# A change to a kernel

A Trainium2 kernel in Tile for eight cores. Each change is traced through the code before it is run; then its result is given, and at the end why.

## The inputs

From the reference program:

~~~python
kernel_name = 'mk_conv_seq_d2_conv_nhwc512_r4_9a4b52'
~~~

The reference program's inputs, by name, type and shape, before any split over the cores:

~~~text
x: bfloat16 [8, 56, 56, 128]
L0_conv_mlp_h1_w: bfloat16 [896, 448]
L0_conv_mlp_w1_w: bfloat16 [896, 448]
L0_conv_mlp_c_w: bfloat16 [128, 128]
L0_conv_reweight_h_w: bfloat16 [128, 128]
L0_conv_reweight_w_w: bfloat16 [128, 128]
L0_conv_param_h: bfloat16 [1, 448]
L0_conv_param_w: bfloat16 [1, 448]
L1_conv_wq: bfloat16 [128, 128]
L1_conv_bq: bfloat16 [128]
L1_conv_wk: bfloat16 [128, 128]
L1_conv_bk: bfloat16 [128]
L1_conv_wv: bfloat16 [128, 128]
L1_conv_bv: bfloat16 [128]
L1_conv_wo: bfloat16 [128, 128]
L1_conv_bo: bfloat16 [128]
L1_conv_ln_gamma: bfloat16 [128]
L1_conv_ln_beta: bfloat16 [128]
L1_conv_spatial_bias: bfloat16 [59, 59]
~~~

## The kernel

This version passes the check below.

~~~python
import numpy as np
import ml_dtypes
import concourse.bass as bass
import concourse.tile as tile
from concourse import mybir
from contextlib import ExitStack
BF = mybir.dt.bfloat16
F16 = mybir.dt.float16
F32 = mybir.dt.float32
ACTF = mybir.ActivationFunctionType
ALU = mybir.AluOpType
PSUM = bass.MemoryType.PSUM
ENG = mybir.EngineType
H = 56
W = 56
C = 128
NG = 8
NF = 112
TOK = H * W
QC = 448
NCHUNK = TOK // QC
def input_shard_spec():
    return {"x": (("core_a", "core_b", "hbm"), None, None, None)}
def _constants():
    t = np.arange(448)
    ke = np.arange(226, 449, 2)
    ko = np.arange(225, 449, 2)
    cst = np.zeros((512, 4, NF), np.float64)
    for grp, ks in ((0, ke), (2, ko)):
        ang = 2 * np.pi * ((np.outer(t, ks)) % 896) / 896.0
        cst[:448, grp, :] = np.cos(ang)
        cst[:448, grp + 1, :] = -np.sin(ang)
    cst = cst.reshape(4, 128, 4, NF).transpose(1, 0, 2, 3)
    n = np.arange(448)
    dst = np.zeros((NF, 4, 448), np.float64)
    for grp, ks in ((0, ke), (2, ko)):
        ang = 2 * np.pi * ((np.outer(ks, 2 * n)) % 896) / 896.0
        wgt = np.where(ks == 448, 0.5, 1.0)[:, None]
        dst[:, grp, :] = -wgt * np.cos(ang)
        dst[:, grp + 1, :] = wgt * np.sin(ang)
    sel = np.zeros((128, 2, 56), np.float64)
    for hh in range(2):
        for w in range(56):
            sel[hh * 64 + w, hh, w] = 1.0
    b16 = ml_dtypes.bfloat16
    fold = np.concatenate([sel[:, 0] + sel[:, 1], sel[:, 0] - sel[:, 1]], axis=1)
    ident = np.concatenate([sel[:, 0], sel[:, 1]], axis=1)
    eye = np.eye(128)
    s4 = np.zeros((128, 4))
    for i in range(4):
        s4[32 * i + 16, i] = 1.0
    hsel = np.zeros((128, 32))
    for i in range(4):
        hsel[32 * i : 32 * i + 16, i] = 1.0
    small = np.concatenate([fold, ident, eye, s4, hsel], axis=1)
    return (
        np.ascontiguousarray(cst.reshape(128, -1)).astype(np.float16),
        dst.reshape(NF, -1).astype(np.float16),
        small.astype(b16),
    )
NT = ((0, 128), (128, 96), (224, 128), (352, 96))
def kernel(tc, ins, outs):
    nc = tc.nc
    with ExitStack() as st:
        _body(tc, nc, ins, outs[0], st)
def _body(tc, nc, ins, out, st):
    cst_np, dst_np, small_np = _constants()
    cst_d = nc.inline_tensor(cst_np, name="dft_fwd")
    dst_d = nc.inline_tensor(dst_np, name="dft_inv")
    small_d = nc.inline_tensor(small_np, name="sel_small")
    x = ins["x"]
    xt = x.tensor if isinstance(x, bass.AP) else x
    x_off = x.offset if isinstance(x, bass.AP) else 0
    def xap(off, dims):
        return bass.AP(xt, x_off + off, dims)
    keep = st.enter_context(tc.tile_pool(name="keep", bufs=1))
    RS = W * C
    small = keep.tile([128, 388], BF, name="small")
    fold = small[:, 0:112]
    ident = small[:, 112:224]
    eye = small[:, 224:352]
    s4 = small[:, 352:356]
    hsel = small[:, 356:388]
    qT = [keep.tile([128, TOK], BF, name=f"qT{g}") for g in range(2)]
    kT = [keep.tile([128, TOK], BF, name=f"kT{g}") for g in range(2)]
    vA = keep.tile([128, 24, 8, 32], BF, name="vA")
    vH = keep.tile([128, 2, 8, 32], BF, name="vH")
    x1T = keep.tile([128, TOK], BF, name="x1T")
    x1k = keep.tile([128, TOK], BF, name="x1k")
    EA = keep.tile([128, 104, 88], BF, name="EA")
    EB = keep.tile([128, 104, 56], BF, name="EB")
    EH = keep.tile([128, 56, 56], BF, name="EH")
    woP = keep.tile([128, 2, 128], BF, name="woP")
    gam = keep.tile([112, 128], BF, name="gam")
    bet = keep.tile([112, 128], BF, name="bet")
    bvb = keep.tile([128, 128], BF, name="bvb")
    rows = keep.tile([1, 128], BF, name="rows")
    ones = keep.tile([1, 448], BF, name="ones")
    frow = keep.tile([1, 128], BF, name="frow")
    lim = keep.tile([1, 2], F32, name="lim")
    nmax = keep.tile([128, 8], F32, name="nmax")
    flag = keep.tile([128, 1], mybir.dt.int32, name="flag")
    wqk = keep.tile([128, 2, 2, 4, 32], BF, name="wqk")
    wqkv = keep.tile([128, 3, 128], BF, name="wqkv")
    bcol = keep.tile([128, 2], F32, name="bcol")
    neghalf = keep.tile([112, 4], F32, name="neghalf")
    pro = ExitStack()
    l0 = pro.enter_context(tc.tile_pool(name="l0", bufs=1))
    l0w = pro.enter_context(tc.tile_pool(name="l0w", bufs=2))
    ps = pro.enter_context(tc.tile_pool(name="psp", bufs=8, space=PSUM))
    def bank(dt=F32, shape=(128, 512)):
        return ps.tile(list(shape), dt, name="bank", tag="bank")
    X = [l0.tile([128, 28, C], BF, name=f"X{b}") for b in range(2)]
    par = l0.tile([1, 2, 448], BF, name="par")
    cst = l0.tile([128, 4, 4, NF], F16, name="cst")
    dst = l0.tile([NF, 4, 448], F16, name="dst")
    mlp = [l0.tile([128, 7, 448], BF, name=f"mlp{b}", tag=f"mt{b}") for b in range(2)]
    wsm = l0.tile([128, 3, 128], BF, name="wsm")
    brow = l0.tile([1, 128], BF, name="brow")
    mlp_names = ("L0_conv_mlp_h1_w", "L0_conv_mlp_w1_w")
    def mlp_load(eng, b):
        eng.dma_start(out=mlp[b][:], in_=ins[mlp_names[b]][:, :].rearrange("(a p) i -> p a i", p=128))
    sb = ins["L1_conv_spatial_bias"]
    nc.sync.dma_start(out=X[0][0:64], in_=xap(0, [[C, 64], [RS, 28], [1, C]]))
    nc.scalar.dma_start(out=X[0][64:120], in_=xap(28 * RS, [[C, 56], [RS, 28], [1, C]]))
    nc.gpsimd.dma_start(out=X[0][120:128], in_=xap(0, [[C, 8], [RS, 28], [1, C]]))
    nc.gpsimd.dma_start(out=small[:], in_=small_d[:, :])
    nc.sync.dma_start(
        out=frow[:, 0:59], in_=sb[:, 0:1].rearrange("a b -> b a"), allow_slow_non_contiguous=True
    )
    nc.sync.dma_start(out=X[1][0:56], in_=xap(0, [[RS, 56], [C, 28], [1, C]]))
    nc.scalar.dma_start(out=X[1][64:120], in_=xap(28 * C, [[RS, 56], [C, 28], [1, C]]))
    nc.gpsimd.dma_start(out=X[1][56:64], in_=xap(0, [[RS, 8], [C, 28], [1, C]]))
    nc.gpsimd.dma_start(out=X[1][120:128], in_=xap(0, [[RS, 8], [C, 28], [1, C]]))
    nc.scalar.dma_start(out=cst[:].rearrange("p a b c -> p (a b c)"), in_=cst_d[:, :])
    nc.gpsimd.dma_start(out=par[:, 0, :], in_=ins["L0_conv_param_h"][:, :])
    nc.gpsimd.dma_start(
        out=par[:, 1, :].rearrange("p (g h) -> p g h", g=8),
        in_=ins["L0_conv_param_w"][:, :].rearrange("p (h g) -> p g h", g=8),
        allow_slow_non_contiguous=True,
    )
    mlp_load(nc.scalar, 0)
    nc.scalar.dma_start(out=dst[:].rearrange("p a b -> p (a b)"), in_=dst_d[:, :])
    mlp_load(nc.scalar, 1)
    def build_tables(row, tag, pool):
        fe_d = nc.dram_tensor(f"fe_{tag}", [128], BF)
        f2_d = nc.dram_tensor(f"f2_{tag}", [127, 112], BF)
        nc.sync.dma_start(out=fe_d[:].unsqueeze(0), in_=row[:])
        f2 = pool.tile([64, 112], BF, name="f2")
        nc.sync.dma_start(out=f2[:, 55:112], in_=bass.AP(fe_d, 0, [[1, 64], [1, 57]]))
        nc.vector.tensor_copy(f2[:, 0:55], f2[:, 110:55:-1])
        nc.sync.dma_start(out=bass.AP(f2_d, 63 * 112, [[112, 64], [1, 112]]), in_=f2[:])
        nc.sync.dma_start(
            out=bass.AP(f2_d, 62 * 112, [[56, 2], [-112, 63], [1, 56]]),
            in_=bass.AP(f2_d, 64 * 112, [[56, 2], [112, 63], [1, 56]]),
        )
        def f2ap(x0, y0, dims):
            return bass.AP(f2_d, (63 + x0) * 112 + 55 + y0, dims)
        for a in range(8):
            nc.sync.dma_start(
                out=EA[16 * a : 16 * a + 16], in_=f2ap(-48 - a, -47, [[1, 16], [112, 104], [1, 88]])
            )
        for a in range(16):
            nc.sync.dma_start(
                out=EB[8 * a : 8 * a + 8], in_=f2ap(-48 - a, -55, [[1, 8], [112, 104], [1, 56]])
            )
        for a in range(16):
            off = -48 - a if a < 8 else -44 - (a - 8)
            nc.sync.dma_start(
                out=EH[8 * a : 8 * a + 8], in_=f2ap(off, -55, [[1, 8], [112, 56], [1, 56]])
            )
    fe = l0.tile([1, 128], BF, name="fe")
    nc.vector.tensor_copy(frow[:, 59:128], frow[:, 58:59].to_broadcast([1, 69]))
    nc.scalar.activation(fe[:], frow[:], ACTF.Exp)
    nc.vector.tensor_reduce(lim[:, 0:1], frow[:], axis=mybir.AxisListType.X, op=ALU.max, apply_absolute_value=True)
    nc.vector.tensor_scalar(lim[:, 0:1], lim[:, 0:1], -3.9, 3.9 * 75.0, op0=ALU.mult, op1=ALU.add)
    nc.vector.tensor_scalar_max(lim[:, 0:1], lim[:, 0:1], 0.0)
    nc.vector.tensor_tensor(lim[:, 1:2], lim[:, 0:1], lim[:, 0:1], op=ALU.mult)
    build_tables(fe, "exp", l0)
    for i, nm in enumerate(("L0_conv_reweight_h_w", "L0_conv_reweight_w_w", "L0_conv_mlp_c_w")):
        nc.gpsimd.dma_start(out=wsm[:, i, :], in_=ins[nm][:, :])
    for i, nm in enumerate(("L1_conv_wq", "L1_conv_wk", "L1_conv_wv")):
        nc.gpsimd.dma_start(out=wqkv[:, i, :], in_=ins[nm][:, :])
    nc.gpsimd.dma_start(out=brow[:], in_=ins["L1_conv_bq"][:].unsqueeze(0))
    nc.gpsimd.dma_start(out=rows[:], in_=ins["L1_conv_bo"][:].unsqueeze(0))
    nc.gpsimd.dma_start(out=bvb[:], in_=ins["L1_conv_bv"][:].partition_broadcast(128))
    nc.gpsimd.dma_start(out=gam[:], in_=ins["L1_conv_ln_gamma"][:].partition_broadcast(112))
    nc.gpsimd.dma_start(out=bet[:], in_=ins["L1_conv_ln_beta"][:].partition_broadcast(112))
    nc.gpsimd.memset(ones[:], 1.0)
    nc.gpsimd.memset(neghalf[:], -0.5)
    nc.gpsimd.memset(wqk[:], 0.0)
    nc.gpsimd.memset(woP[:], 0.0)
    for g in range(2):
        for i in range(4):
            r0 = 64 * g + 16 * i
            nc.gpsimd.dma_start(
                out=woP[32 * i : 32 * i + 16, g, :], in_=ins["L1_conv_wo"][r0 : r0 + 16, :]
            )
    nc.gpsimd.memset(vA[:], 0.0)
    nc.gpsimd.memset(vH[:], 0.0)
    nc.gpsimd.memset(vA[:, :, :, 16:17], 1.0)
    nc.gpsimd.memset(vH[0:64, 0, :, 16:17], 1.0)
    nc.gpsimd.memset(vH[64:128, 1, :, 16:17], 1.0)
    flip = [0]
    def evac(o, i):
        flip[0] ^= 1
        if flip[0]:
            nc.vector.tensor_copy(o, i)
        else:
            nc.scalar.copy(o, i)
    Xg = [l0.tile([128, 8, 28 * 16], BF, name=f"Xg{b}") for b in range(2)]
    for b in range(2):
        for q in range(2):
            o = Xg[b][:, 4 * q : 4 * q + 4].rearrange("p g (j s) -> p g j s", s=16)
            i = X[b][:, :, 64 * q : 64 * q + 64].rearrange("p j (g s) -> p g j s", s=16)
            if q == 0:
                nc.vector.tensor_copy(o, i)
            else:
                nc.scalar.copy(o, i)
    tok = [None, None]
    U = [l0.tile([128, 4, 2, 448], F16, name=f"U{b}", tag=f"u{b}") for b in range(2)]
    rec = [l0.tile([128, 4, 512], BF, name=f"rec{b}") for b in range(2)]
    mlpT = [l0.tile([128, 4, 896], BF, name=f"mlpT{b}") for b in range(2)]
    hsb = [l0.tile([112, 4, 448], BF, name=f"hs{b}") for b in range(2)]
    abT = l0.tile([128, 2, 56], F32, name="abT")
    xT = l0.tile([128, TOK], BF, name="xT")
    thr = l0.tile([112, 2, 448], F32, name="thr")
    wT = l0.tile([128, 2, 128], BF, name="wT")
    wc = l0.tile([128, 128], F16, name="wc")
    for b in range(2):
        nc.gpsimd.memset(rec[b][:, :, 448:512], 0.0)
    def hview(ap, j):
        return ap.rearrange("p (hh j i w) -> p j i hh w", hh=2, j=7, i=4)[:, j]
    def wview(ap, j):
        return ap.rearrange("p (h ww j i) -> p j i ww h", ww=2, j=7, i=4)[:, j]
    def fold_in(b):
        for gh in range(2):
            for kt in range(4):
                rows_ = 128 if kt < 3 else 64
                p = bank()
                for gi in range(4):
                    nc.tensor.matmul(
                        p[:rows_, gi * 112 : gi * 112 + 112],
                        lhsT=Xg[b][:, 4 * gh + gi, 128 * kt : 128 * kt + rows_],
                        rhs=fold,
                        start=True,
                        stop=True,
                    )
                evac(
                    U[b][:rows_, kt].rearrange("p s (g w) -> p g s w", g=8)[:, 4 * gh : 4 * gh + 4],
                    p[:rows_, :448].rearrange("p (g s w) -> p g s w", g=4, s=2),
                )
    def thresholds():
        for b in range(2):
            p = bank()
            nc.tensor.matmul(p[:112, :448], lhsT=ones[:, 0:112], rhs=par[:, b, :], start=True, stop=True)
            nc.vector.tensor_scalar_max(thr[:, b, :], p[:112, :448], 0.0)
            nc.gpsimd.tensor_tensor(thr[:, b, :], thr[:, b, :], thr[:, b, :], op=ALU.mult)
    def small_weights():
        for i in range(2):
            p = bank(BF, (128, 128))
            nc.tensor.transpose(p[:], wsm[:, i, :], eye)
            evac(wT[:, i, :], p[:])
        p = bank()
        nc.tensor.matmul(p[:, :128], lhsT=wsm[:, 2, :], rhs=eye, start=True, stop=False)
        nc.tensor.matmul(p[:, :128], lhsT=eye, rhs=eye, start=False, stop=True)
        evac(wc[:], p[:, :128])
        brp = l0.tile([1, 2, 4, 32], BF, name="brp")
        nc.gpsimd.memset(brp[:], 0.0)
        nc.gpsimd.tensor_copy(brp[:, :, :, 0:16], brow[:].rearrange("p (g i d) -> p g i d", g=2, i=4))
        for i in range(2):
            nc.gpsimd.tensor_copy(
                wqk[:, i, :, :, 0:16], wqkv[:, i, :].rearrange("p (g i d) -> p g i d", g=2, i=4)
            )
        p = bank()
        for g in range(2):
            nc.tensor.matmul(
                p[:, g : g + 1],
                lhsT=brp[:, g].rearrange("p i d -> p (i d)"),
                rhs=ones[:, 0:1],
                start=True,
                stop=True,
            )
        nc.vector.tensor_copy(bcol[:], p[:, 0:2])
    def mlp_transpose(b):
        for nt, (n0, nn) in enumerate(NT):
            p = bank(BF, (128, 896))
            for ob in range(7):
                nc.tensor.transpose(
                    p[:nn, ob * 128 : ob * 128 + 128], mlp[b][:, ob, n0 : n0 + nn], eye
                )
            evac(mlpT[b][:nn, nt, :], p[:nn, :])
    def x_transpose():
        for j in range(7):
            p = bank()
            for i in range(4):
                nc.tensor.matmul(
                    p[:, i * 112 : i * 112 + 112], lhsT=X[0][:, 4 * j + i, :], rhs=ident, start=True, stop=True
                )
            evac(hview(xT[:], j), p[:, :448].rearrange("p (i hh w) -> p i hh w", i=4, hh=2))
    def spectrum(b):
        hs = hsb[b]
        for par_i in range(2):
            pr = bank()
            pi = bank()
            for ri, pp in enumerate((pr, pi)):
                for kt in range(4):
                    rows_ = 128 if kt < 3 else 64
                    nc.tensor.matmul(
                        pp[:112, :448],
                        lhsT=cst[:rows_, kt, 2 * par_i + ri, :],
                        rhs=U[b][:rows_, kt, par_i, :],
                        start=kt == 0,
                        stop=kt == 3,
                    )
            s0 = l0w.tile([112, 448], F32, name="s0", tag="s0")
            s1 = l0w.tile([112, 448], F32, name="s1", tag="s1")
            nc.scalar.activation(s0[:], pr[:112, :448], ACTF.Square)
            nc.scalar.activation(s1[:], pi[:112, :448], ACTF.Square)
            nc.vector.tensor_add(s0[:], s0[:], s1[:])
            nc.vector.tensor_tensor(s1[:], s0[:], thr[:, b, :], op=ALU.is_lt)
            for ri, pp in enumerate((pr, pi)):
                nc.vector.scalar_tensor_tensor(
                    hs[:, 2 * par_i + ri, :], pp[:112, :448], 1.0 / 448.0, s1[:], op0=ALU.mult, op1=ALU.mult
                )
    def inverse(b):
        for nt, (n0, nn) in enumerate(NT):
            p = bank()
            for grp in range(4):
                nc.tensor.matmul(
                    p[:nn, :448],
                    lhsT=dst[:, grp, n0 : n0 + nn],
                    rhs=hsb[b][:, grp, :],
                    start=grp == 0,
                    stop=False,
                )
            hh = nt // 2
            t0 = 2 * (n0 - 224 * hh)
            for g in range(8):
                nc.tensor.matmul(
                    p[:nn, g * 56 : g * 56 + 56],
                    lhsT=Xg[b][:, g, t0 : t0 + 2 * nn : 2],
                    rhs=ident[:, hh * 56 : hh * 56 + 56],
                    start=False,
                    stop=g == 7,
                )
            evac(rec[b][:nn, nt, 0:448], p[:nn, :448])
    def mix(b):
        tok[b] = l0.tile([128, 28, C], BF, name=f"tok{b}", tag=f"mt{b}")
        for g in range(8):
            p = bank()
            for nt, (n0, nn) in enumerate(NT):
                for hh in range(2):
                    nc.tensor.matmul(
                        p[64 * hh : 64 * hh + 64, :448],
                        lhsT=rec[b][:nn, nt, 56 * g : 56 * g + 64],
                        rhs=mlpT[b][:nn, nt, 448 * hh : 448 * hh + 448],
                        start=nt == 0,
                        stop=nt == 3,
                    )
            evac(tok[b][:, :, 16 * g : 16 * g + 16], p[:, :448].rearrange("p (j s) -> p j s", s=16))
    def means(b):
        pm = bank()
        k = 0
        for src in (X[b], tok[b]):
            for j in range(28):
                nc.tensor.matmul(pm[:, :56], lhsT=src[:, j, :], rhs=fold[:, 0:56], start=k == 0, stop=k == 55)
                k += 1
        mT = l0w.tile([128, 56], BF, name="mT", tag="mT")
        nc.scalar.mul(mT[:], pm[:, :56], 1.0 / 56.0)
        pa = bank()
        nc.tensor.matmul(pa[:, :56], lhsT=wT[:, b, :], rhs=mT[:], start=True, stop=True)
        nc.scalar.copy(abT[:, b, :], pa[:, :56])
    def pre_sum(b, j, view):
        p = bank()
        nc.tensor.matmul(p[:, :448], lhsT=wc[:], rhs=view(xT[:], j), start=True, stop=False)
        for i in range(4):
            nc.tensor.matmul(
                p[:, i * 112 : i * 112 + 112], lhsT=tok[b][:, 4 * j + i, :], rhs=ident, start=False, stop=i == 3
            )
        return p[:, :448].rearrange("p (i hh w) -> p i hh w", i=4, hh=2)
    fold_in(0)
    thresholds()
    fold_in(1)
    spectrum(0)
    mlp_transpose(0)
    spectrum(1)
    small_weights()
    inverse(0)
    x_transpose()
    mix(0)
    mlp_transpose(1)
    inverse(1)
    means(0)
    A = l0.tile([128, TOK], BF, name="A", tag="u0")
    tB = l0.tile([128, TOK], BF, name="tB", tag="u1")
    for j in range(7):
        nc.scalar.copy(hview(A[:], j), pre_sum(0, j, hview))
    mix(1)
    for j in range(7):
        src = pre_sum(1, j, wview)
        sc = abT[:, 0, :].rearrange("p (ww j i) -> p j i ww", ww=2, j=7)[:, j].unsqueeze(3).to_broadcast([128, 4, 2, 56])
        nc.vector.tensor_tensor(wview(tB[:], j), src, sc, op=ALU.mult)
    means(1)
    for j in range(7):
        sl = slice(j * QC, j * QC + QC)
        av = A[:, sl].rearrange("p (h w) -> p h w", h=8)
        nc.gpsimd.tensor_tensor(
            av, av, abT[:, 1, 8 * j : 8 * j + 8].unsqueeze(2).to_broadcast([128, 8, 56]), op=ALU.mult
        )
        nc.vector.tensor_add(x1T[:, sl], A[:, sl], tB[:, sl])
        xv = x1T[:, sl].rearrange("p (a w) -> p a w", a=8)
        nc.vector.tensor_copy(
            x1k[:, 384 * j : 384 * j + 384].rearrange("p (t a b) -> p a t b", t=3, a=8),
            xv[:, :, 0:48].rearrange("p a (t b) -> p a t b", t=3)[:, :, :, ::-1],
        )
        nc.scalar.copy(
            x1k[:, 2688 + 64 * j : 2752 + 64 * j].rearrange("p (a b) -> p a b", a=8), xv[:, :, 48:56][:, :, ::-1]
        )
    def make_k(pb, j, g):
        sl = slice(j * QC, j * QC + QC)
        p = pb()
        nc.tensor.matmul(
            p[:, :448], lhsT=wqk[:, 1, g].rearrange("p i d -> p (i d)"), rhs=x1k[:, sl], start=True, stop=True
        )
        nc.vector.tensor_copy(kT[g][:, sl], p[:, :448])
    def make_q(pb, j, g):
        sl = slice(j * QC, j * QC + QC)
        p = pb()
        nc.tensor.matmul(
            p[:, :448], lhsT=wqk[:, 0, g].rearrange("p i d -> p (i d)"), rhs=x1T[:, sl], start=True, stop=True
        )
        nc.vector.tensor_scalar_add(qT[g][:, sl], p[:, :448], bcol[:, g : g + 1])
    def make_v(pb, t0):
        p = pb()
        for i in range(4):
            kt = t0 + i
            nc.tensor.matmul(
                p[:, i * 128 : i * 128 + 128],
                lhsT=x1k[:, 128 * kt : 128 * kt + 128],
                rhs=wqkv[:, 2, :],
                start=True,
                stop=True,
            )
        nc.vector.tensor_tensor(
            vA[:, t0 : t0 + 4, :, 0:16],
            p[:, :512].rearrange("p (t h d) -> p t h d", t=4, h=8),
            bvb[:].rearrange("p (h d) -> p h d", h=8).unsqueeze(1).to_broadcast([128, 4, 8, 16]),
            op=ALU.add,
        )
    def make_vh(pb):
        p = pb()
        for i in range(2):
            nc.tensor.matmul(
                p[64 * i : 64 * i + 64, 0:128], lhsT=x1k[:, 3072:3136], rhs=wqkv[:, 2, :], start=True, stop=True
            )
        for i in range(2):
            nc.vector.tensor_tensor(
                vH[64 * i : 64 * i + 64, i, :, 0:16],
                p[64 * i : 64 * i + 64, 0:128].rearrange("p (h d) -> p h d", h=8),
                bvb[64 * i : 64 * i + 64].rearrange("p (h d) -> p h d", h=8),
                op=ALU.add,
            )
    make_q(bank, 0, 0)
    make_k(bank, 0, 0)
    make_k(bank, 1, 0)
    make_v(bank, 0)
    make_v(bank, 4)
    pro.close()
    att = ExitStack()
    wk = att.enter_context(tc.tile_pool(name="wk", bufs=4, reuse_waits="tile"))
    wk1 = att.enter_context(tc.tile_pool(name="wk1", bufs=2, reuse_waits="tile"))
    pS = att.enter_context(tc.tile_pool(name="pS", bufs=2, space=PSUM, reuse_waits="tile"))
    pO = att.enter_context(tc.tile_pool(name="pO", bufs=1, space=PSUM, reuse_waits="tile"))
    def spare(g):
        return lambda: pO.tile([128, 512], F32, name="pmisc", tag=f"po{g}")
    units = []
    for c in range(NCHUNK):
        units += [(c, 0, kt, i) for kt in range(24) for i in range(4)]
        units += [(c, 2, 24, i) for i in range(4)]
        units += [(c, 1, kt, i) for kt in range(24) for i in range(4)]
    steps = [units[n : n + 3] for n in range(0, len(units), 3)]
    po_of = {}
    ctx_of = {}
    pm_of = {}
    jobs = []
    def window(kt, c):
        if kt < 21:
            hb, wc_ = kt // 3, kt % 3
            dh = 8 * c - 8 * hb + 48
            dw = 32 - 16 * wc_
            return EA[:, dh : dh + 8, dw : dw + 56]
        dh = 8 * c - 16 * (kt - 21) + 48
        return EB[:, dh : dh + 8, :]
    def front(n):
        grp = steps[n]
        nu = len(grp)
        sp = pS.tile([128, 3, 512], F32, name="sp", tag="sp")
        pr = wk.tile([128, 3, QC], BF, name="pr", tag="pr")
        pm = wk.tile([128, 3, QC], BF, name="pm", tag="pm", bufs=5)
        for u, (c, g, kt, i) in enumerate(grp):
            q0 = c * QC
            if g < 2:
                nc.tensor.matmul(
                    sp[:, u, :QC],
                    lhsT=kT[g][32 * i : 32 * i + 32, 128 * kt : 128 * kt + 128],
                    rhs=qT[g][32 * i : 32 * i + 32, q0 : q0 + QC],
                    start=True,
                    stop=True,
                )
            else:
                for gg in range(2):
                    for hf in range(2):
                        nc.tensor.matmul(
                            sp[64 * hf : 64 * hf + 64, u, 224 * gg : 224 * gg + 224],
                            lhsT=kT[gg][32 * i : 32 * i + 32, 3072:3136],
                            rhs=qT[gg][32 * i : 32 * i + 32, q0 + 224 * hf : q0 + 224 * hf + 224],
                            start=True,
                            stop=True,
                        )
        nc.scalar.activation(pr[:, :nu, :], sp[:, :nu, :QC], ACTF.Exp, scale=0.25)
        u = 0
        while u < nu:
            v = u
            while v < nu and grp[v][:3] == grp[u][:3]:
                v += 1
            c, g, kt, _ = grp[u]
            if g < 2:
                nc.vector.tensor_tensor(
                    pm[:, u:v, :].rearrange("p u (r w) -> p u r w", r=8),
                    pr[:, u:v, :].rearrange("p u (r w) -> p u r w", r=8),
                    window(kt, c).unsqueeze(1).to_broadcast([128, v - u, 8, 56]),
                    op=ALU.mult,
                )
            else:
                nc.vector.tensor_tensor(
                    pm[:, u:v, :].rearrange("p u (x r w) -> p (u x) r w", x=2, r=4),
                    pr[:, u:v, :].rearrange("p u (x r w) -> p (u x) r w", x=2, r=4),
                    EH[:, 8 * c : 8 * c + 4, :].unsqueeze(1).to_broadcast([128, 2 * (v - u), 4, 56]),
                    op=ALU.mult,
                )
            u = v
        pm_of[n] = pm
    def po_tile(c, g):
        if (c, g) not in po_of:
            po_of[(c, g)] = pO.tile([128, 512], F32, name="po", tag=f"po{g}")
        return po_of[(c, g)]
    def back(n):
        pm = pm_of.pop(n)
        for u, (c, g, kt, i) in enumerate(steps[n]):
            if g < 2:
                nc.tensor.matmul(
                    po_tile(c, g)[32 * i : 32 * i + 32, :QC],
                    lhsT=vA[:, kt, 4 * g + i, :],
                    rhs=pm[:, u, :],
                    start=g == 0 and kt == 0,
                    stop=g == 1 and kt == 23,
                    skip_group_check=True,
                )
                if g == 1 and kt == 23 and i == 3:
                    start_finish(c, 1)
            else:
                for gg in range(2):
                    for hf in range(2):
                        nc.tensor.matmul(
                            po_tile(c, gg)[32 * i : 32 * i + 32, 224 * hf : 224 * hf + 224],
                            lhsT=vH[:, hf, 4 * gg + i, :],
                            rhs=pm[:, u, 224 * gg : 224 * gg + 224],
                            start=gg == 1 and hf == 0,
                            stop=gg == 0 and hf == 1,
                            skip_group_check=True,
                        )
                if i == 3:
                    start_finish(c, 0)
    def gather_out(c, stage, pool):
        every = pool.tile([128, 8, 512], BF, name="every", tag="every")
        with tc.collective(replica_groups=[list(range(8))], shared_outs=[every[:]], sems=1) as cc:
            (recv,) = cc.sems
            inc = cc.remote_dma_broadcast_einops(every[:], stage, remote_sem=recv, repeat="R p f -> S p R f")
            cc.wait_inc(recv, inc, acquire=[every[:]])
        nc.sync.dma_start(
            out=bass.AP(out.tensor if isinstance(out, bass.AP) else out, c * QC * C, [[512, 112], [TOK * C, 8], [1, 512]]),
            in_=every[:112],
        )
    def finish(c, g, po, pool, spare, xs, after, gather_out):
        cr = pool.tile([128, QC], BF, name="cr", tag="cr")
        nc.vector.tensor_copy(cr[:], po[:, :QC])
        yield 2
        pd = spare()
        for t in range(4):
            nc.tensor.matmul(
                pd[:112, 4 * t : 4 * t + 4], lhsT=cr[:, 112 * t : 112 * t + 112], rhs=s4, start=True, stop=True
            )
        rf = pool.tile([112, 16], F32, name="rf", tag="rf")
        nc.vector.reciprocal(rf[:], pd[:112, :16])
        yield 1
        rc = pool.tile([112, 16, 32], BF, name="rc", tag="rc")
        nc.vector.tensor_copy(rc[:], rf[:].unsqueeze(2).to_broadcast([112, 16, 32]))
        yield 2
        pb = spare()
        for t in range(4):
            nc.tensor.matmul(
                pb[:, 112 * t : 112 * t + 112],
                lhsT=rc[:, 4 * t : 4 * t + 4].rearrange("p i d -> p (i d)"),
                rhs=eye[:112, :112],
                start=True,
                stop=True,
            )
        yield 1
        cn = pool.tile([128, QC], BF, name="cn", tag=f"cn{g}")
        nc.vector.tensor_tensor(cn[:], cr[:], pb[:, :QC], op=ALU.mult)
        ctx_of[(c, g)] = cn
        if g == 0:
            yield 1
            yield from after()
            return
        yield 2
        pj = spare()
        for t in range(4):
            o = pj[:112, 128 * t : 128 * t + 128]
            for gg in range(2):
                nc.tensor.matmul(
                    o, lhsT=ctx_of[(c, gg)][:, t:QC:4], rhs=woP[:, gg, :], start=gg == 0, stop=False
                )
            nc.tensor.matmul(o, lhsT=xs[:, t:QC:4], rhs=eye, start=False, stop=False)
            nc.tensor.matmul(o, lhsT=ones[:, 0:112], rhs=rows[:], start=False, stop=True)
            yield 1
        rs = pool.tile([112, 4, 128], F32, name="rs", tag="rs")
        nc.vector.tensor_copy(rs[:].rearrange("p t c -> p (t c)"), pj[:112, :])
        yield 1
        stt = pool.tile([112, 4, 6], F32, name="stt", tag="stt")
        mv = pool.tile([112, 4, 2], F32, name="mv", tag="mv")
        for t in range(4):
            nc.vector.bn_stats(stt[:, t, :], rs[:, t, :])
            nc.vector.bn_aggr(mv[:, t, :], stt[:, t, :])
            yield 1
        rstd = pool.tile([112, 4], F32, name="rstd", tag="rstd")
        nc.gpsimd.tensor_scalar(rstd[:], mv[:, :, 1], 1e-5, None, op0=ALU.add)
        nc.gpsimd.tensor_tensor(rstd[:], rstd[:], neghalf[:], op=ALU.pow)
        yield 2
        y = pool.tile([112, 4, 128], F32, name="y", tag="y")
        for t in range(4):
            nc.vector.tensor_scalar(
                y[:, t, :], rs[:, t, :], mv[:, t, 0:1], rstd[:, t : t + 1], op0=ALU.subtract, op1=ALU.mult
            )
            yield 1
        nc.gpsimd.tensor_tensor(y[:], y[:], gam[:].unsqueeze(1).to_broadcast([112, 4, 128]), op=ALU.mult)
        stage = pool.tile([128, 512], BF, name="stage", tag="stage")
        nc.gpsimd.memset(stage[96:128, :], 0.0)
        nc.gpsimd.tensor_tensor(
            stage[:112].rearrange("p (t c) -> p t c", t=4),
            y[:],
            bet[:].unsqueeze(1).to_broadcast([112, 4, 128]),
            op=ALU.add,
        )
        gather_out(c, stage[:])
    def norms(j, pb):
        sl = slice(j * QC, j * QC + QC)
        tiles = (qT[0], qT[1], kT[0], kT[1])
        sq = wk1.tile([128, 4, QC], BF, name="sq", tag="sq", bufs=1)
        for t, src in enumerate(tiles):
            nc.gpsimd.tensor_tensor(sq[:, t, :], src[:, sl], src[:, sl], op=ALU.mult)
        yield 5
        p = pb()
        for t in range(4):
            nc.tensor.matmul(p[32 * t : 32 * t + 32, :QC], lhsT=hsel, rhs=sq[:, t, :], start=True, stop=True)
        nc.vector.tensor_reduce(nmax[:, j : j + 1], p[:, :QC], axis=mybir.AxisListType.X, op=ALU.max)
        yield 1
    def raise_flag():
        nm = wk1.tile([128, 1], BF, name="nm", bufs=1)
        nc.vector.tensor_reduce(nm[:], nmax[:, 0:7], axis=mybir.AxisListType.X, op=ALU.max)
        yield 1
        p = spare(0)()
        nc.tensor.matmul(p[0:1, 0:128], lhsT=nm[:], rhs=eye, start=True, stop=True)
        row = wk1.tile([1, 128], F32, name="row", bufs=1)
        nc.vector.tensor_copy(row[:], p[0:1, 0:128])
        yield 1
        top = wk1.tile([1, 2], F32, name="top", bufs=1)
        fl1 = wk1.tile([1, 8], BF, name="fl1", bufs=1)
        nc.vector.tensor_tensor(row[:, 0:64], row[:, 0:64], row[:, 64:128], op=ALU.mult)
        nc.vector.tensor_reduce(top[:, 0:1], row[:, 0:64], axis=mybir.AxisListType.X, op=ALU.max)
        nc.vector.tensor_tensor(top[:, 1:2], top[:, 0:1], lim[:, 1:2], op=ALU.is_lt)
        nc.vector.tensor_scalar(
            fl1[:], top[:, 1:2].to_broadcast([1, 8]), -1.0, 1.0, op0=ALU.mult, op1=ALU.add
        )
        yield 2
        p = spare(0)()
        nc.tensor.matmul(p[:, 0:8], lhsT=ones[:, 0:128], rhs=fl1[:], start=True, stop=True)
        fl = wk1.tile([128, 8], BF, name="fl", bufs=1)
        nc.vector.tensor_copy(fl[:], p[:, 0:8])
        yield 2
        fla = wk1.tile([128, 8, 8], BF, name="fla", bufs=1)
        with tc.collective(replica_groups=[list(range(8))], shared_outs=[fla[:]], sems=1) as cc:
            (recv,) = cc.sems
            inc = cc.remote_dma_broadcast_einops(fla[:], fl[:], remote_sem=recv, repeat="R p f -> S p R f")
            cc.wait_inc(recv, inc, acquire=[fla[:]])
        fl2 = wk1.tile([128, 8], F32, name="fl2", bufs=1)
        nc.gpsimd.tensor_copy(fl2[:], fla[:, :, 0])
        for w in (4, 2, 1):
            nc.gpsimd.tensor_tensor(fl2[:, 0:w], fl2[:, 0:w], fl2[:, w : 2 * w], op=ALU.add)
        nc.gpsimd.tensor_copy(flag[:], fl2[:, 0:1])
    def after_half(c):
        def run():
            if c + 1 < NCHUNK:
                make_q(spare(0), c + 1, 0)
                yield 2
                make_q(spare(0), c + 1, 1)
                yield 2
                yield from norms(c + 1, spare(0))
                if c + 2 == NCHUNK:
                    yield from raise_flag()
        return run
    def start_finish(c, g):
        q0 = c * QC
        jobs.append(
            finish(
                c, g, po_of.pop((c, g)), wk1, spare(g), x1T[:, q0 : q0 + QC], after_half(c),
                lambda c, stage: gather_out(c, stage, wk1),
            )
        )
    def produce():
        pb = spare(1)
        items = []
        for j in range(2, 7):
            items.append(lambda j=j: make_k(pb, j, 0))
            if j < 6:
                items.append(lambda j=j: make_v(pb, 4 * j))
        items.append(lambda: make_vh(pb))
        items.append(lambda: make_q(pb, 0, 1))
        for j in (6, 0, 1, 2, 3, 4, 5):
            items.append(lambda j=j: make_k(pb, j, 1))
        for it in items:
            it()
            yield 1
        yield from norms(0, pb)
    active = []
    def tick():
        while jobs:
            active.append([0, jobs.pop(0)])
        for e in list(active):
            if e[0] > 0:
                e[0] -= 1
                if e[0] > 0:
                    continue
            try:
                e[0] = next(e[1])
            except StopIteration:
                active.remove(e)
    LAG = 3
    def guarded():
        with ExitStack() as es:
            gp = es.enter_context(tc.tile_pool(name="gp", bufs=1))
            gw = es.enter_context(tc.tile_pool(name="gw", bufs=2))
            gS = es.enter_context(tc.tile_pool(name="gS", bufs=4, space=PSUM))
            gO = es.enter_context(tc.tile_pool(name="gO", bufs=1, space=PSUM))
            f4 = gp.tile([1, 128], BF, name="f4")
            nc.vector.tensor_scalar(f4[:], frow[:], 4.0, None, op0=ALU.mult)
            build_tables(f4, "raw", gp)
            stages = gp.tile([128, NCHUNK, 512], BF, name="stages")
            with tc.For_i(0, NCHUNK, 1) as c:
                cols = bass.ds(c * QC, QC)
                drow = bass.ds(c * 8, 56)
                qc = [gp.tile([128, QC], BF, name=f"qc{g}") for g in range(2)]
                xc = gp.tile([128, QC], BF, name="xc")
                ta = gp.tile([128, 56, 88], BF, name="ta")
                tb = gp.tile([128, 56, 56], BF, name="tb")
                th = gp.tile([64, 8, 56], BF, name="th")
                for g in range(2):
                    nc.vector.tensor_copy(qc[g][:], qT[g][:, cols])
                nc.vector.tensor_copy(xc[:], x1T[:, cols])
                nc.vector.tensor_copy(ta[:], EA[:, drow, :])
                nc.vector.tensor_copy(tb[:], EB[:, drow, :])
                nc.vector.tensor_copy(th[:], EH[0:64, bass.ds(c * 8, 8), :])
                def biases(kt):
                    if kt < 21:
                        dh, dw = 48 - 8 * (kt // 3), 32 - 16 * (kt % 3)
                        return ta[:, dh : dh + 8, dw : dw + 56]
                    if kt < 24:
                        dh = 48 - 16 * (kt - 21)
                        return tb[:, dh : dh + 8, :]
                    return th[:]
                def scores(g, i, kt, shift=None):
                    r = 128 if kt < 24 else 64
                    p = gS.tile([128, 512], F32, name="gs", tag="gs")
                    nc.tensor.matmul(
                        p[:r, :QC],
                        lhsT=kT[g][32 * i : 32 * i + 32, 128 * kt : 128 * kt + r],
                        rhs=qc[g][32 * i : 32 * i + 32, :],
                        start=True,
                        stop=False,
                    )
                    nc.tensor.matmul(p[:r, :QC], lhsT=eye[:r, :r], rhs=biases(kt), start=False, stop=shift is None)
                    if shift is not None:
                        nc.tensor.matmul(p[:r, :QC], lhsT=ones[:, 0:r], rhs=shift, start=False, stop=True)
                    return r, p
                def misc():
                    return gO.tile([128, 512], F32, name="gm", tag="gm")
                for g in range(2):
                    po = gO.tile([128, 512], F32, name="gpo", tag=f"gpo{g}")
                    for i in range(4):
                        top = gw.tile([128, QC], F32, name="top", tag="top")
                        for kt in range(25):
                            r, p = scores(g, i, kt)
                            if kt == 0:
                                nc.vector.tensor_copy(top[:], p[:, :QC])
                            else:
                                nc.vector.tensor_tensor(top[:r], top[:r], p[:r, :QC], op=ALU.max)
                        tob = gw.tile([128, QC], BF, name="tob", tag="tob")
                        nc.vector.tensor_copy(tob[:], top[:])
                        pm_ = misc()
                        for t in range(4):
                            nc.tensor.matmul(
                                pm_[:112, 128 * t : 128 * t + 128],
                                lhsT=tob[:, 112 * t : 112 * t + 112],
                                rhs=eye,
                                start=True,
                                stop=True,
                            )
                        m4 = gw.tile([112, 4], BF, name="m4", tag="m4")
                        nc.vector.tensor_reduce(
                            m4[:],
                            pm_[:112, :].rearrange("p (t k) -> p t k", t=4),
                            axis=mybir.AxisListType.X,
                            op=ALU.max,
                        )
                        nc.vector.tensor_scalar(m4[:], m4[:], -1.0, None, op0=ALU.mult)
                        pn = misc()
                        for t in range(4):
                            nc.tensor.matmul(
                                pn[0:1, 112 * t : 112 * t + 112],
                                lhsT=m4[:, t : t + 1],
                                rhs=eye[:112, :112],
                                start=True,
                                stop=True,
                            )
                        shift = gw.tile([1, QC], BF, name="shift", tag="shift")
                        nc.vector.tensor_copy(shift[:], pn[0:1, :QC])
                        for kt in range(25):
                            r, p = scores(g, i, kt, shift[:])
                            pe = gw.tile([128, QC], BF, name="pe", tag="pe")
                            nc.scalar.activation(pe[:r], p[:r, :QC], ACTF.Exp, scale=0.25)
                            vv = vA[:, kt, 4 * g + i, :] if kt < 24 else vH[0:64, 0, 4 * g + i, :]
                            nc.tensor.matmul(
                                po[32 * i : 32 * i + 32, :QC],
                                lhsT=vv,
                                rhs=pe[:r],
                                start=kt == 0,
                                stop=kt == 24,
                                skip_group_check=True,
                            )
                    for _ in finish(
                        0, g, po, gw, misc, xc, lambda: (),
                        lambda _, stage: nc.vector.tensor_copy(
                            stages[:, bass.ds(c, 1), :], stage.unsqueeze(1)
                        ),
                    ):
                        pass
            for c in range(NCHUNK):
                gather_out(c, stages[:, c, :], gw)
    jobs.append(produce())
    with tc.manual_schedule(engines={ENG.PE, ENG.Activation, ENG.DVE}):
        for n in range(len(steps) + LAG):
            if n < len(steps):
                front(n)
            if n >= LAG:
                back(n - LAG)
            tick()
        while active:
            tick()
    att.close()
    unsafe = nc.values_load(flag[0:1, 0:1], min_val=0, max_val=8)
    with tc.If(unsafe > 0):
        guarded()
~~~

## The check

Each version is built for the chip and then run in the instruction-level simulator with its race detector on. The run must end, and the outputs must be finite and agree with the reference within bounds. A version can fail by a data race, a semaphore race, a deadlock, NaN or inf, wrong values, a read of memory that it has not written, or a refusal by the build. The simulator fills memory that was never written with NaN and refuses most reads of bytes that still belong to an earlier tile. Tile gives a tile its slot at its first write; tiles of one tag take their slots in the order in which the code first writes them, while other ready work may be reordered; a deadlock over slots is found when the kernel is built.

## Change 1, to the kernel above

~~~diff
--- before.py
+++ after.py
@@ -679,7 +679,7 @@
         fl1 = wk1.tile([1, 8], BF, name="fl1", bufs=1)
         nc.vector.tensor_tensor(row[:, 0:64], row[:, 0:64], row[:, 64:128], op=ALU.mult)
         nc.vector.tensor_reduce(top[:, 0:1], row[:, 0:64], axis=mybir.AxisListType.X, op=ALU.max)
-        nc.vector.tensor_tensor(top[:, 1:2], top[:, 0:1], lim[:, 1:2], op=ALU.is_lt)
+        nc.vector.tensor_tensor(top[:, 1:2], top[:, 0:1], lim[:, 1:2], op=ALU.is_gt)
         nc.vector.tensor_scalar(
             fl1[:], top[:, 1:2].to_broadcast([1, 8]), -1.0, 1.0, op0=ALU.mult, op1=ALU.add
         )
~~~

### Trace

1. There is one hunk, in `raise_flag`. The second operation on `top` changes from `op=ALU.is_lt` to `op=ALU.is_gt`. The output is `top[:, 1:2]` ([1,1] F32 in SBUF) and the inputs are `top[:, 0:1]` and `lim[:, 1:2]`. No shape, tag, bank or semaphore moves.

2. Legality: a VectorE compare with two SBUF inputs, both on partition 0, so the start quadrants match. `lim[:, 1:2]` is written in the prologue by `lim*lim`; `top[:, 0:1]` by the `tensor_reduce` just above. Both have producers before the read.

3. Meaning. `fl1 = -1*top[1] + 1`. Before, fl1 = 0 if top < lim², else 1. After, fl1 = 0 if top > lim², else 1. With a bias near zero, lim = 3.9·75 = 292.5 and lim² is about 85556. If the norm products lie below that, fl1 turns from 0 to 1 on each core. `fla` receives eight copies, and `fl2` is halved by w = 4, 2, 1, giving 8. `flag` = 8, within `max_val=8`. So `unsafe > 0` holds, and `guarded()` runs after the fast path has written `out`.

4. Can cores disagree on the branch and hang in the collective inside it? The sum is over all eight cores' flags, so every core gets the same sum, 8 or any other value. All enter or none does.

5. Are operands of `guarded` live after `pro.close()` and `att.close()`? `frow`, `qT`, `kT`, `vA`, `vH`, `x1T`, `EA`, `EB`, `EH`, `small`, `ones`, `rows`, `woP` come from `keep`. `qT` covers chunks 0 to 6 for both g (`make_q(0)` plus `after_half`), `kT` has j 0 to 6, and `vA` has t0 = 0,4 and then 8,12,16,20. All are written.

6. Tables: f4 = 4·frow, and `build_tables(f4, "raw", gp)` refills EA/EB/EH with 4·bias through new DRAM tensors. The scores are q·k + 4·bias and `Exp` has `scale=0.25`, giving 0.25·q·k + bias: the exponent whose factors the fast path multiplies.

7. Windows: c = 0 gives drow 0..55, c = 3 gives 24..79, c = 6 gives 48..103, inside 104. In `ta`, dh = 48 − 8·hb runs 48 to 0, and adding 8c returns the fast path's 8c − 8hb + 48. In `tb`, 48, 32, 16. `th` takes partitions 0 to 63, rows 8c..8c+7; c = 6 ends at 55, inside 56. Partitions 0 to 63 use offset −48−a, the half that carries rows from 8c.

8. Maximum: kt = 0 writes all of `top`, later tiles max into it, and kt = 24 touches 64 rows. `pm_` columns 0 to 511 are all written by t = 0..3 before the reduce. The shift is −max per query, the same for all keys, so its bf16 rounding cancels on division. Exponents stay near or below 0.

9. PSUM: does one head's `start` erase another's sum? Each head writes `po[32*i : 32*i + 32]`, one quadrant. The Trainium skill's PSUM page states that a clear reaches the bank on only the quadrants written, so i = 1 leaves i = 0 alone. For each i, kt = 0 starts and kt = 24 stops. In the `p` of `scores`, the start precedes the bias and shift additions over the same columns. Banks: 4 + `gm` + two `gpo` = 7 of 8.

10. `finish(0, g, ...)`: g = 0 stores `ctx_of[(0,0)]`, and `yield from ()` ends. g = 1 reads both entries made in this loop pass. vH column 16 is one on partitions 0 to 63, so the denominator counts 24·128 + 64 = 3136 keys. `stage` rows 96 to 127 are zeroed, then rows 0 to 111 written; `stages` slot c receives all 128.

11. Output: is the second write to `out` unordered against the fast path's? Both go through `gather_out` and `nc.sync.dma_start` over the same chunk. The DMA page warns that a shared queue does not order writes; the kernel has no hand-made semaphores there, and the framework tracks write-after-write and places waits. Remote arrivals in `every` are met by `cc.wait_inc` before the store.

12. If the draw instead had top > lim², the flag would become 0 and the fast result stand; its exponents might overflow. The input values are not printed, so this stays a residual risk.

13. Weighing: the likely effect is a needless run of the stable path, whose arithmetic reproduces the same softmax, projection and normalisation. The riskiest new access is its rewrite of EA/EB/EH and `out`, closed by tracked dependencies and the uniform flag. The forecast is a pass, slower.

Verdict before the run: it passes the check (chance of passing: 77 in 100).

### Result

The version failed with a data race.

~~~text
concourse.bass_interp.WorkerRaceCondition: Worker process crashed during simulation: 1 (exit code 1), 2 (exit code 1), 3 (exit code 1), 4 (exit code 1), 5 (exit code 1), 6 (exit code 1), 7 (exit code 1), 8 (exit code 1)
Worker 1 raised bass_rust.PsumBankConflict: PSUM bank conflict (core 0): PE WRITE(gs_7910) and the earlier PE WRITE(gs_7910) both use PSUM bank 1, partitions 0-31, and nothing orders them: the earlier instruction is PE instruction #8092 and engine PE is only synchronized with PE instructions through #8082. PSUM collision: two Tensor Engine matmuls from different row tiles (stationary operands at SBUF partitions 32 and 0, tiling mode 32x128) write the same PSUM bank quadrant (partitions 0-127 and 0-127) without ordering. The PE array runs different row tiles of one tiling mode concurrently; on  [cut]
Prior Instruction I-7911 :  PE Matmult out=[dt.float32@gs_7910_set:[[512, 128], [1, 448]]] in=[dt.bfloat16@qc0_7458_set+14336:[[448, 32], [1, 448]], dt.bfloat16@kT0_100_set+100864:[[3136, 32], [1, 128]]] start_tensor_calc=True stop_tensor_calc=False tile_size=(32, 128) tile_position=(32, 0) ldweights=False  layer=timed_kernel
Current Instruction I-7913 :  PE Matmult out=[dt.float32@gs_7910_set:[[512, 128], [1, 448]]] in=[dt.bfloat16@shift_7880_set:[[448, 1], [1, 448]], dt.bfloat16@ones_114_set:[[448, 1], [1, 128]]] start_tensor_calc=False stop_tensor_calc=True tile_size=(32, 128) tile_position=(0, 0) ldweights=False  update:S[PE_88]+=3 layer=timed_kernel
Prior Instruction Traceback:
File "kernel.py", line 65, in kernel
_body(tc, nc, ins, outs[0], st)
File "kernel.py", line 873, in _body
guarded()
File "kernel.py", line 839, in guarded
r, p = scores(g, i, kt, shift[:])
File "kernel.py", line 785, 
~~~

## Trying a fix

The message, cut after "concurrently; on", names two Tensor Engine writes to `gs_7910`, bank 1. Prior I-7911 is the query-key product at row tile 32, so i = 1; its `kT` offset 100864 = 32*3136 + 512 gives kt = 4. Current I-7913 is `lhsT=ones[:, 0:r], rhs=shift`, one row at tile 0. Both use mode 32x128, and program order does not order different row tiles; synchronization reached only #8082, before #8092. `is_gt` set it off by sending the run into `guarded()`. For i = 2 and 3 the slip recurs. Keeping the compare, the repair can add the shift outside the 32-row mode. Broadcasting it in a separate `misc()` bank and adding it through `eye[:r, :r]` does so, matching the bias product. No other printed group mixes 32-row tiles at different positions.

~~~diff
--- before.py
+++ after.py
@@ -792,5 +792,5 @@
                     nc.tensor.matmul(p[:r, :QC], lhsT=eye[:r, :r], rhs=biases(kt), start=False, stop=shift is None)
                     if shift is not None:
-                        nc.tensor.matmul(p[:r, :QC], lhsT=ones[:, 0:r], rhs=shift, start=False, stop=True)
+                        nc.tensor.matmul(p[:r, :QC], lhsT=eye[:r, :r], rhs=shift[:r], start=False, stop=True)
                     return r, p
                 def misc():
@@ -834,6 +834,9 @@
                                 stop=True,
                             )
-                        shift = gw.tile([1, QC], BF, name="shift", tag="shift")
-                        nc.vector.tensor_copy(shift[:], pn[0:1, :QC])
+                        shift = gw.tile([128, QC], BF, name="shift", tag="shift")
+                        nc.vector.tensor_copy(shift[0:1, :], pn[0:1, :QC])
+                        pw = misc()
+                        nc.tensor.matmul(pw[:, :QC], lhsT=ones[:, 0:128], rhs=shift[0:1, :], start=True, stop=True)
+                        nc.vector.tensor_copy(shift[:], pw[:, :QC])
                         for kt in range(25):
                             r, p = scores(g, i, kt, shift[:])
~~~

Each `gs` bank then holds one 32-row product and full-height or 64-row products at row 0, the mixture that the maximum pass already ran for i = 1. The broadcast has its own bank, and its copy preserves the bf16 values. `shift` keeps 896 bytes per partition, and `gm` still has one slot, so space is unchanged. What remains is the guarded path's unseen tail: the runtime slices, the final gathers and the second store of `out`. Chance of passing: 77 in 100.

The patched version passed the check.

The run confirms that moving the shift sum out of the 32-row mode removes the conflict, and that nothing hidden behind it fails; the patched version was not run on a chip. It cures the fault and keeps `is_gt`. The two hunks were only run together. Given up: one more matmul and copy per head, in sequence through the single `gm` slot. Placing `ones` and `shift` at partition `32 * i` would likely also do, so leaving the 32-row mode was not the only possible repair.

## Why change 1 failed

The Trainium skill's PSUM page gives the rule that decides the case: two TensorE writes from different row tiles of one tiling mode into one bank and quadrant collide if they run at the same time. Within one tile, Tile itself adds nothing to queue order between two TensorE accesses to one bank.

These lines also stand in the passing kernel. There `is_lt` evidently left the flag at 0, so `tc.If(unsafe > 0)` skipped `guarded()`.

On a chip the harm is unclear: such a pair collides there, but whether the full-array `eye` matmul between them separates it was not tried.

The trace in hindsight. Step 9 went wrong. It says "In the `p` of `scores`, the start precedes the bias and shift additions over the same columns" and took program order as sufficient. It checked quadrants, start and stop flags and the bank count, but never which array rows each matmul occupies. The operands show that: the slice of `kT[g]` starts at partition 0, 32, 64 or 96, while `ones = keep.tile([1, 448], BF, name="ones")` always starts at 0.

By contrast, the fast path in `front` gives each unit its own bank through `sp[:, u, ...]`, and within a unit there is one `i`. Step 13 named the rewrite of EA/EB/EH and `out` as the riskiest access; the patched version passed with that rewrite in place. Its forecast of a pass missed the conflict that step 9 overlooked. Step 3 was right that the flag would rise and `guarded()` run, and the seven banks of step 9 hold, in the patched version too.

To carry over. When a flipped condition brings a dormant branch to life, list for each PSUM bank and quadrant in it the start partition and row count of every `lhsT` whose product lands there. Matmuls from different row tiles of one tiling mode into one bank and quadrant need an ordering beyond the TensorE queue.
